# A change to a kernel

A Trainium2 kernel in raw Bass. Each change is traced through the code before it is run; then its result is given, and at the end why.

## The inputs

From the reference program:

~~~python
kernel_name = 'mk_prb_d1_jaxref_r4_ad87c6'
~~~

The reference program's inputs, by name, type and shape:

~~~text
L0_attn_x: float32 [2, 2048, 256]
L0_attn_slope_rate: float32 [8, 1, 1]
L0_attn_qkvu_w: float32 [1024, 256]
L0_attn_qkvu_b: float32 [1024]
L0_attn_out_w: float32 [256, 256]
L0_attn_out_b: float32 [256]
L0_attn_theta: float32 [8, 1, 32]
L0_ffn_w_router: float32 [256, 8]
L0_ffn_w1: float32 [8, 256, 1024]
L0_ffn_b1: float32 [8, 1024]
L0_ffn_w2: float32 [8, 1024, 256]
L0_ffn_b2: float32 [8, 256]
~~~

## The kernel

This version passes the check below. Parts that the changes do not touch are left out, as marked.

~~~python
from contextlib import ExitStack
import numpy as np
import concourse.bass as bass
from concourse import mybir
F32 = mybir.dt.float32
F16 = mybir.dt.float16
BF16 = mybir.dt.bfloat16
I32 = mybir.dt.int32
U32 = mybir.dt.uint32
ALU = mybir.AluOpType
ACT = mybir.ActivationFunctionType
AX = mybir.AxisListType
P = 128
BATCH, SEQ, D = 2, 2048, 256
HEADS, HD = 8, 32
EXPERTS, FF = 8, 1024
KC = D // P
CHUNKS = SEQ // P
TILES = BATCH * CHUNKS
FC = FF // P
SORTED = TILES + EXPERTS - 1
ROW = D + 2
# ... lines 23 to 26 left out
TWO_PI_B = float(2 * np.pi - TWO_PI_A)
ROUND = 1.5 * 2.0 ** 23
PI_IN = 3.1415925
WPIECE = 2048
PIECES = 2 * EXPERTS
KV, RT, Q, U = 0, 512, 520, 776
PCOLS = 4 * D + EXPERTS
# ... lines 34 to 40 stand in the diff
PADS = SORTED - TILES
def need(engine, sem, count):
    if not isinstance(count, int) or count > 0:
        engine.wait_ge(sem, count)
def live(t, n):
    return not isinstance(t, int) or 0 <= t < n
def steps(eng, n, lead, lag, step):
    pairs = (n - lead - PEEL) // 2
    for t in range(-lead, PEEL):
        step(t, t & 1)
    with eng.Fori(0, pairs) as k:
        step(k * 2 + PEEL, 0)
        step(k * 2 + PEEL + 1, 1)
    for t in range(PEEL + 2 * pairs, n + lag):
        step(t, t & 1)
def moe_steps(eng, lag, step, begin=None):
    assert (SORTED - MOE_PEEL) % MOE_ROWS == 0
    for t in range(MOE_PEEL):
        step(t, t)
    with eng.Fori(0, (SORTED - MOE_PEEL) // MOE_ROWS) as k:
        if begin:
            begin(k * MOE_ROWS + MOE_PEEL, MOE_PEEL)
        for u in range(MOE_ROWS):
            step(k * MOE_ROWS + MOE_PEEL + u, (MOE_PEEL + u) % MOE_ROWS)
    if begin:
        begin(SORTED, SORTED % MOE_ROWS)
    for t in range(SORTED, SORTED + lag):
        step(t, t % MOE_ROWS)
def view(t, off, cols):
    return t[:, bass.ds(off, cols)]
def build(nc, x, slope, wqkvu, bqkvu, wout, bout, theta, wexp, b1, b2, out, xn_d, sorted_d):
    ctx = ExitStack()
    with ctx:
        def sb(name, cols, dt=F32):
            return ctx.enter_context(nc.sbuf_tensor(name, [P, cols], dt))
        region = sb("region", PIECES * WPIECE)
# ... lines 77 to 80 left out
        ring = part(CHUNKS * SLOT)
        qT = part(2 * 512)
        kT_now = part(512)
        assert at[0] == CHUNKS * SLOT + STATE_AT
# ... lines 85 to 89 left out
        slots = region[:, 0:(CHUNKS + 1) * SLOT].rearrange("p (c w) -> p c w", w=SLOT)
        def state(c):
            return region[:, bass.ds(c * SLOT + STATE_AT, D)]
        assert at[0] <= PIECES * WPIECE
        xy = sb("xy", CHUNKS * D)
        stg = sb("stg", 2 * WPIECE)
# ... lines 96 to 103 left out
        bias_room = stg[0:4 * D // P, 2 * PCOLS + D:2 * PCOLS + D + 4 * P]
        bias_f = bias_room[:, 0:P]
        bias_part = [bias_room[:, P * (q + 1):P * (q + 1) + P // 2].bitcast(BF16) for q in range(3)]
        qbd = sb("qbd", 1024)
        rows_buf = sb("rows_buf", 4 * ROW)
        theta_row = stg[:, 2 * PCOLS:2 * PCOLS + D]
        moe_x = [work[:, k * D:(k + 1) * D].bitcast(F16) for k in range(2)]
        moe_h = work[:, 512:1536]
# ... lines 112 to 120 stand in the diff
        ones = sb("ones", P)
        upper = sb("upper", P)
        ones_s = sb("ones_s", P, BF16)
        bias_p = sb("bias_p", 4 * D, BF16)
        neghalf = sb("neghalf", 1)
        halfpi = sb("halfpi", 1)
        pad_row = sb("pad_row", ROW)
# ... lines 128 to 144 left out
        ssq = sb("ssq", PIECES + 1)
        tot = sb("tot", PIECES + 1)
        expo = sb("expo", PIECES + 1, I32)
        scale = sb("scale", PIECES + 1)
        inv = sb("inv", PIECES + 1)
        inv_p = sb("inv_p", 1)
        b1_cols = sb("b1_cols", EXPERTS * FC)
        b1_sq = sb("b1_sq", EXPERTS * FC)
        hsc = sb("hsc", 8 * EXPERTS)
        ps = [ctx.enter_context(nc.psum_tensor(f"bank{i}", [P, 512], F32)) for i in range(8)]
        xT_bank, kv_bank, lg_bank = (ps[0], ps[5]), (ps[1], ps[6]), (ps[2], ps[7])
        S = {}
        for n in """theta_in const_in wp_in xn_ready xT_psum xhi_ready xlo_ready kv_psum k_act v_ready lg_ready rope_k kT_psum kT_ready
            k_now v_now state_psum state_ready stat var_ready rstd_ready pad_set pad_out q_psum q_act rope_q qT_psum
            q_moved s_psum s_masked w_part w_ready u_psum o_psum o_moved z_ready ms_psum ms_ready rms_ready xb_ready
            y_psum y_ready gp_const angle tab sines mask_part rows bias_t bias_in es_ready
            route_a pad_step route_act route_pe route_b disp_tag ssq_ready tot_ready scale_step scale_ready hi_ready lo_ready
            b_late b1_sum b1_tot xt_psum moe_xhi moe_xlo h_rows_psum h_rows_ready h_psum h_ready hhi_ready hlo_ready ye_psum y_summed ye_ready
            ids_ready""".split():
            S[n] = ctx.enter_context(nc.semaphore(n))
        for n, k in (("x_in", 2), ("xn_out", 2), ("row_out", 2), ("disp_in", 4), ("disp_out", 4), ("w_in", 2),
# ... lines 166 to 171 stand in the diff
        @block.sync
# ... lines 173 to 181 stand in the diff
                    if live(i, CHUNKS):
                        g = b * CHUNKS + i
                        need(sp, S["x_in"][par], 8 * (g - par))
                        if b:
                            sp.wait_ge(S["row_out"][par], 8 * (i - par) + 16)
                        sp.dma_start(view(xy, i * D, D), x[bass.ds(g * P, P), :]).then_inc(S["x_in"][par], 16)
                    if live(t, CHUNKS):
                        g = b * CHUNKS + t
                        sp.wait_ge(S["xn_ready"], g + 1)
                        sp.dma_start(xn_d[bass.ds(g * P, P), :], xn[:, par * D:(par + 1) * D]).then_inc(S["xn_out"][par], 16)
                steps(sp, CHUNKS, 4, 0, step_a)
                def step_b(t, par, b=b):
                    i = t - 1
                    if live(i, CHUNKS):
# ... lines 196 to 205 stand in the diff
                        sp.wait_ge(S["y_ready"], g + 1)
                        need(sp, S["row_out"][par], 8 * (g - par))
                        sp.dma_start(out[bass.ds(g * P, P), :], view(xy, i * D, D)).then_inc(S["row_out"][par], 16)
                    if live(t, CHUNKS):
                        g = b * CHUNKS + t
                        need(sp, S["s_psum"], 2 * g)
                        sp.wait_ge(S["kT_ready"], (b + 1) * CHUNKS)
                        sp.dma_start(kT_now, view(ring, t * SLOT, 512)).then_inc(S["k_now"], 16)
                sp.wait_ge(S["v_ready"], (b + 1) * CHUNKS)
                if b < BATCH - 1:
                    steps(sp, CHUNKS, 0, 4, step_b)
                else:
                    load_piece(0)
                    load_piece(1)
                    for t in range(CHUNKS + 4):
                        step_b(t, t & 1)
            for slot in range(4):
                sp.wait_ge(S["disp_out"][slot], 16 * TILES // 4)
# ... lines 224 to 229 stand in the diff
                sp.dma_start(moe_rows[slot], sorted_d[bass.ds(t * P, P), :]).then_inc(S["xs_in"][slot], 16)
            moe_steps(sp, 0, load_sorted)
        @block.gpsimd
        def _(gp):
            K = S["gp_const"]
            gp.iota(ini[:, 0:CHUNKS], [[P, CHUNKS]], base=0, channel_multiplier=1).then_inc(K, 1)
            gp.wait_ge(K, 1)
# ... lines 237 to 261 left out
            gp.partition_all_reduce(tot[:, PIECES:PIECES + 1], ssq[:, PIECES:PIECES + 1], P, bass.bass_isa.ReduceOp.add).then_inc(S["tot_ready"], 1)
            def angles(c):
                gp.tensor_scalar(view(ring, c * SLOT + SIN_AT, D), theta_row, view(pos0, c, 1), None, ALU.mult).then_inc(S["angle"], 1)
# ... lines 265 to 276 left out
                angles(t)
            gp.memset(qbd[:, :], 0.0).then_inc(K, 1)
            gp.iota(tag[:, :].bitcast(I32).rearrange("p (t c) -> p t c", c=2)[:, :, 1:2], [[P, TILES], [0, 1]], base=0,
                    channel_multiplier=1).then_inc(K, 1)
            gp.iota(ini[:, :], [[P, SORTED]], base=0, channel_multiplier=0).then_inc(K, 1)
            gp.wait_ge(K, 12)
            gp.tensor_copy(starts[:, :], ini[:, :]).then_inc(K, 1)
# ... lines 284 to 289 stand in the diff
            for b in range(BATCH):
                if b:
                    for t in range(4):
                        deviation(b, t, t & 1)
                    with gp.Fori(0, (CHUNKS - 4) // 2) as k:
# ... lines 295 to 300 stand in the diff
                        w = w_now[:, (1 - par) * D:(2 - par) * D]
                        need(gp, S["o_psum"], g - 1)
                        need(gp, S["w_ready"], g)
                        gp.tensor_tensor(w, final_state, state(i + 1),
                                         ALU.subtract).then_inc(S["w_part"], 1)
                        gp.tensor_tensor(w_term, state(i), es_row[:, :], ALU.mult).then_inc(S["w_part"], 1)
                        gp.wait_ge(S["w_part"], 2 * g + 2)
# ... lines 308 to 317 stand in the diff
                        q = 1 - par
                        need(gp, S["y_ready"], g - 1)
                        gp.wait_ge(S["ms_ready"], g + 1)
                        gp.tensor_tensor(rms[:, q:q + 1], mse[:, q:q + 1], neghalf[:, :], ALU.pow).then_inc(S["rms_ready"], 1)
                    if b == BATCH - 1 and 0 < t <= CHUNKS:
                        for r in (2 * t - 2, 2 * t - 1):
                            dst = rows_buf[:, (r % 4) * ROW:(r % 4 + 1) * ROW]
                            gp.wait_ge(S["disp_in"][r % 4], 16 * (r // 4 + 1))
                            gp.tensor_copy(dst[:, D:D + 2].bitcast(U32), tag[:, 2 * r:2 * r + 2].bitcast(U32)).then_inc(S["disp_tag"], 1)
                            gp.wait_ge(S["disp_tag"], r + 1)
                            gp.indirect_dma_start(sorted_d[:, :], bass.IndirectOffsetOnAxis(ap=posi[:, r:r + 1], axis=0),
                                                  dst, None).then_inc(S["disp_out"][r % 4], 16)
                        if t <= PADS:
                            gp.wait_ge(S["pad_set"], 2)
                            gp.indirect_dma_start(sorted_d[:, :], bass.IndirectOffsetOnAxis(ap=pad_posi[:, t - 1:t], axis=0),
                                                  pad_row[:, :], None).then_inc(S["pad_out"], 16)
                gp.wait_ge(S["state_ready"], 2 * (b + 1) * CHUNKS)
                gp.wait_ge(S["rows"], 2)
                gp.wait_ge(S["const_in"], 64)
                if b < BATCH - 1:
                    steps(gp, CHUNKS, 0, 3, step_b)
                else:
                    gp.wait_ge(S["route_b"], 3)
                    for t in range(CHUNKS + 3):
# ... lines 342 to 349 stand in the diff
            for t in range(SORTED):
                slot = t % 4
                gp.wait_ge(S["ye_ready"], t + 1)
                gp.wait_ge(S["ids_ready"], t + 1)
                gp.indirect_dma_start(out[:, :], bass.IndirectOffsetOnAxis(ap=ids[:, slot:slot + 1], axis=0),
                                      moe_y[slot], None, bounds_check=last_row, oob_is_err=False,
                                      compute_op=ALU.add).then_inc(S["ye_out"][slot], 16)
            for slot in range(4):
                gp.wait_ge(S["ye_out"][slot], 16 * len(range(slot, SORTED, 4)))
        @block.scalar
        def _(act):
            C = S["const_in"]
# ... lines 362 to 366 left out
            act.dma_start(b1_cols[:, :], b1).then_inc(C, 16)
            act.wait_ge(C, 64)
            act.activation(es[:, :], slope_bc[:, :], ACT.Exp).then_inc(S["es_ready"], 1)
            act.wait_ge(S["es_ready"], 1)
            act.activation(hsc[:, 0:EXPERTS], es[:, :], ACT.Silu).then_inc(S["es_ready"], 1)
            act.wait_ge(S["wp_in"], 16)
            act.activation(w_hi, stg[:, 0:2 * PCOLS], ACT.Square, accum_out=ssq[:, PIECES:PIECES + 1]).then_inc(S["ssq_ready"], 1)
# ... lines 374 to 377 left out
            act.activation(w_hi, stg[:, 0:2 * PCOLS], ACT.Copy, scale=scale[:, PIECES:PIECES + 1]).then_inc(S["hi_ready"], 1)
            act.wait_ge(S["gp_const"], 3)
            def sines(c, par):
                r, size = angle_now[par], size_now[par]
                act.wait_ge(S["tab"], 5 * c + 5)
                act.activation(size, r, ACT.Abs).then_inc(S["sines"], 1)
                act.wait_ge(S["sines"], 3 * c + 1)
                act.activation(view(ring, c * SLOT + SIN_AT, D), r, ACT.Sin).then_inc(S["sines"], 1)
# ... lines 386 to 396 stand in the diff
                    if live(t, CHUNKS):
                        g = b * CHUNKS + t
                        act.wait_ge(S["xT_psum"], g + 1)
                        act.activation(view(ring, t * SLOT + X_AT, P).bitcast(F16), xT_bank[par][:, 0:D], ACT.Copy,
                                       scale=XS).then_inc(S["xhi_ready"], 1)
                    i = t - 1
                    if b == 0 and live(i, CHUNKS):
                        sines(i, 1 - par)
                    if live(i, CHUNKS):
# ... lines 406 to 409 left out
                        act.activation(act_k[:, q * D:(q + 1) * D], kv_bank[q][:, 0:D], ACT.Silu, scale=inv_p[:, :]).then_inc(S["k_act"], 1)
                        act.activation(view(ring, i * SLOT + V_AT, D), kv_bank[q][:, D:2 * D], ACT.Copy, scale=inv_p[:, :]).then_inc(S["v_ready"], 1)
                        act.activation(view(logits, g * EXPERTS, EXPERTS), lg_bank[q][:, 0:EXPERTS],
                                       ACT.Copy, scale=inv_p[:, :]).then_inc(S["lg_ready"], 1)
                    i = t - 2
                    if live(i, CHUNKS):
                        g = b * CHUNKS + i
                        act.wait_ge(S["kT_psum"], g + 1)
                        act.activation(view(ring, i * SLOT, 512), ps[3][:, :], ACT.Copy).then_inc(S["kT_ready"], 1)
                if b:
                    act.wait_ge(S["s_psum"], 2 * b * CHUNKS)
                    act.wait_ge(S["o_psum"], b * CHUNKS)
                    act.wait_ge(S["rope_q"], 2 * b * CHUNKS)
                else:
                    act.wait_ge(S["scale_ready"], 2)
                steps(act, CHUNKS, 0, 2, step_a)
                if b == BATCH - 1:
                    act.wait_ge(S["route_a"], 8)
                    act.activation(small[:, 320:576], small[:, 64:320], ACT.Exp).then_inc(S["route_act"], 1)
# ... lines 429 to 435 stand in the diff
                        q = 1 - par
                        act.wait_ge(S["qT_psum"], g + 1)
                        need(act, S["s_psum"], 2 * g)
                        for h in range(2):
                            act.activation(qbd[64 * h:64 * h + 64, :].rearrange("p (a h n) -> p a h n", a=4, h=2)[:, :, h, :],
                                           ps[0][64 * h:64 * h + 64, :].rearrange("p (a n) -> p a n", a=4),
                                           ACT.Copy).then_inc(S["q_moved"], 1)
                        need(act, S["o_psum"], g - 1)
                        act.activation(qT[:, q * 512:(q + 1) * 512], ps[0][:, :], ACT.Copy).then_inc(S["q_moved"], 1)
                    if live(t, CHUNKS):
                        g = b * CHUNKS + t
# ... lines 447 to 455 stand in the diff
                        act.wait_ge(S["o_psum"], g + 1)
                        need(act, S["z_ready"], 2 * g)
# ... lines 458 to 465 stand in the diff
                            act.dma_start(rows_buf[:, (r % 4) * ROW:(r % 4) * ROW + D], xn_d[r * P:(r + 1) * P, :]).then_inc(S["disp_in"][r % 4], 16)
                act.wait_ge(S["rope_k"], 2 * (b + 1) * CHUNKS)
                act.wait_ge(S["gp_const"], 10)
                if b < BATCH - 1:
                    steps(act, CHUNKS, 0, 2, step_b)
                else:
                    act.wait_ge(S["route_b"], 3)
                    for t in range(CHUNKS + 3):
                        step_b(t, t & 1)
# ... lines 475 to 482 stand in the diff
                    act.wait_ge(S["xt_psum"], t + 1)
                    need(act, S["h_rows_psum"], 2 * (t - 1))
                    act.activation(moe_x[m % 2][:, 0:D], ps[0][:, 0:D], ACT.Copy, scale=XS).then_inc(S["moe_xhi"], 1)
                i = t - 2
                if live(i, SORTED):
                    for n in range(2):
# ... lines 489 to 493 left out
                if live(i, SORTED):
                    k, r = m % 4, (m - 4) % MOE_ROWS
                    act.wait_ge(S["y_summed"], i + 1)
                    need(act, S["ye_out"][k], 4 * (i - k))
                    act.activation(moe_y[k], moe_s, ACT.Copy, scale=moe_rows[r][:, D:D + 1]).then_inc(S["ye_ready"], 1)
                i = t - 1
                if live(i, SORTED):
                    for n in range(2):
                        act.wait_ge(S["h_rows_psum"], 2 * i + n + 1)
                        need(act, S["h_psum"], 2 * i - 1 + n)
                        act.activation(moe_h_rows[:, n * 512:(n + 1) * 512], ps[1 + n][:, :],
                                       ACT.Copy).then_inc(S["h_rows_ready"], 1)
            moe_steps(act, 4, step)
        @block.vector
        def _(dve):
            v = nc.vector
            T = S["tab"]
            def reduce_angles(part, c, par):
                far, r = view(ring, c * SLOT + SIN_AT, D), angle_now[par]
                if part == 0:
                    dve.wait_ge(S["angle"], c + 1)
                    v.tensor_scalar(turns, far, float(1 / (2 * np.pi)), ROUND, ALU.mult, ALU.add).then_inc(T, 1)
                elif part == 1:
                    dve.wait_ge(T, 5 * c + 1)
                    v.tensor_scalar(turns, turns, ROUND, None, ALU.subtract).then_inc(T, 1)
                elif part == 2:
                    dve.wait_ge(T, 5 * c + 2)
                    need(dve, S["sines"], 3 * c - 3)
                    v.scalar_tensor_tensor(r, turns, -TWO_PI_A, far, ALU.mult, ALU.add).then_inc(T, 1)
                elif part == 3:
                    dve.wait_ge(T, 5 * c + 3)
                    v.scalar_tensor_tensor(r, turns, -TWO_PI_B, r, ALU.mult, ALU.add).then_inc(T, 1)
# ... lines 526 to 529 left out
            count = [0]
            def chain(ins):
                count[0] += 1
                ins.then_inc(E, 1)
                dve.wait_ge(E, count[0])
            def power(total, e, up, down, done=None):
                chain(v.tensor_scalar(e, total.bitcast(I32), 23, None, ALU.logical_shift_right))
                chain(v.tensor_scalar(e, e, 3.0, None, ALU.add))
                chain(v.tensor_scalar(e, e, 1, None, ALU.logical_shift_right))
                chain(v.tensor_scalar(up.bitcast(I32), e, -1.0, 206.0, ALU.mult, ALU.add))
                chain(v.tensor_scalar(up.bitcast(I32), up.bitcast(I32), 23, None, ALU.logical_shift_left))
                chain(v.tensor_scalar(e, e, 48.0, None, ALU.add))
                last = v.tensor_scalar(down.bitcast(I32), e, 23, None, ALU.logical_shift_left)
                if done is None:
                    chain(last)
                else:
                    last.then_inc(done, 1)
            def routing(dve):
# ... lines 548 to 564 left out
                for q in range(2):
                    dve.wait_ge(S["xn_out"][q], 8 * TILES)
                v.reduce_max(top, L, AX.X).then_inc(A, 1)
# ... lines 568 to 574 left out
                v.tensor_tensor(by_tile(pick), by_tile(pick),
                                rank.rearrange("p (a e) -> p a e", a=1).broadcast_to([P, TILES, EXPERTS]), ALU.mult).then_inc(A, 1)
                dve.wait_ge(A, 5)
                v.reduce_max(red, by_tile(pick), AX.X).then_inc(A, 1)
# ... lines 579 to 584 left out
                for e in range(EXPERTS):
                    ins = v.tensor_tensor_scan(incl[:, e * TILES:(e + 1) * TILES], one,
                                               ps[4][:, e * TILES:(e + 1) * TILES], 0.0, ALU.mult, ALU.add)
# ... lines 588 to 591 left out
                v.tensor_scalar(whole, i3[:, :, TILES - 1], float(P - 1), None, ALU.add).then_inc(A, 1)
# ... lines 593 to 599 left out
                v.tensor_tensor(incl, incl, ps[3][:, 0:TE], ALU.add).then_inc(A, 1)
# ... lines 601 to 603 left out
                v.tensor_tensor_scan(ends, one[:, 0:EXPERTS], padded, 0.0, ALU.mult, ALU.add).then_inc(A, 1)
# ... lines 605 to 607 left out
                v.tensor_tensor(i3, i3, padded.rearrange("p (e a) -> p e a", a=1).broadcast_to([P, EXPERTS, TILES]),
                                ALU.add).then_inc(A, 1)
                dve.wait_ge(A, 17)
                v.tensor_tensor(incl, incl, onehot, ALU.mult).then_inc(A, 1)
                dve.wait_ge(A, 18)
                v.reduce_sum(red, incl.rearrange("p (e t) -> p t e", e=EXPERTS), AX.X).then_inc(A, 1)
# ... lines 614 to 620 left out
                v.reduce_sum(passed, over.rearrange("p (j e) -> p j e", e=EXPERTS), AX.X).then_inc(A, 1)
                dve.wait_ge(A, 22)
                v.tensor_scalar(exp_of[:, :], passed, float(EXPERTS - 1), None, ALU.min).then_inc(S["route_b"], 1)
                v.tensor_tensor_scan(till, one[:, 0:EXPERTS], count_f, 0.0, ALU.mult, ALU.add).then_inc(F, 1)
# ... lines 625 to 627 left out
                v.tensor_tensor(before, before, count_f, ALU.add).then_inc(F, 1)
# ... lines 629 to 634 left out
                v.tensor_tensor(po, po, count_f.rearrange("p (a e) -> p a e", a=1).broadcast_to([P, PADS, EXPERTS]),
                                ALU.mult).then_inc(F, 1)
                dve.wait_ge(F, 6)
                v.reduce_sum(pad_sum[:, 0:PADS], po, AX.X).then_inc(F, 1)
                dve.wait_ge(F, 7)
                v.tensor_tensor(pad_sum[:, 0:PADS], pad_sum[:, 0:PADS], pos0[:, 0:PADS], ALU.add).then_inc(F, 1)
# ... lines 641 to 643 left out
                v.reduce_sum(red, by_tile(ex), AX.X).then_inc(A, 1)
                dve.wait_ge(A, 23)
                v.reciprocal(tag[:, 0::2], red).then_inc(S["route_b"], 1)
            def statistics(b, t, par):
                g = b * CHUNKS + t
                dve.wait_ge(S["x_in"][par], 8 * (g - par) + 16)
                v.bn_stats(st6[:, 6 * par:6 * par + 6], view(xy, t * D, D)).then_inc(S["stat"], 1)
            def variance(b, t, par):
# ... lines 652 to 655 left out
                v.tensor_scalar(vare[:, par:par + 1], mv[:, 2 * par + 1:2 * par + 2], LN_EPS, None, ALU.add).then_inc(S["var_ready"], 1)
            def rope(src, dst, c, done):
                d4 = dst.rearrange("p (h s d) -> p h s d", h=HEADS, s=2)
                s3 = src.rearrange("p (h d) -> p h d", d=HD)
                for n, at_col in enumerate((COS_AT, SIN_AT)):
                    v.tensor_tensor(d4[:, :, n, :], s3, view(ring, c * SLOT + at_col, D).rearrange("p (h d) -> p h d", d=HD),
                                    ALU.mult).then_inc(done, 1)
            dve.wait_ge(S["tot_ready"], 1)
            pr = slice(PIECES, PIECES + 1)
            power(tot[:, pr], expo[:, pr], scale[:, pr], inv[:, pr])
            v.tensor_scalar(inv_p[:, :], inv[:, pr], 1.0 / XS, None, ALU.mult).then_inc(S["scale_ready"], 1)
            dve.wait_ge(S["gp_const"], 9)
            v.tensor_scalar(ones_s[:, :], ones[:, :], scale[:, pr], XS, ALU.mult, ALU.mult).then_inc(S["scale_ready"], 1)
# ... lines 669 to 673 left out
            dve.wait_ge(S["es_ready"], 1)
            v.tensor_tensor(zT[:, 0:P], upper[:, :], ident[:, :], ALU.add).then_inc(M, 1)
            v.tensor_scalar(slope_bc[:, :], es[:, :], -1.0, None, ALU.add).then_inc(M, 1)
            dve.wait_ge(M, 2)
            for h in range(HEADS):
                ins = v.tensor_scalar(mask[:, h * P:(h + 1) * P], zT[:, 0:P], slope_bc[:, h:h + 1], 1.0, ALU.mult, ALU.add)
            ins.then_inc(S["rows"], 1)
# ... lines 681 to 686 stand in the diff
                dve.wait_ge(S["tot_ready"], k + 2)
                power(tot[:, k:k + 1], expo[:, k:k + 1], scale[:, k:k + 1], inv[:, k:k + 1], S["scale_ready"])
# ... lines 689 to 695 stand in the diff
                    i = t + 2
                    measured = live(i, CHUNKS) and not (b == 0 and isinstance(t, int) and i < 2)
                    tables = b == 0 and live(t, CHUNKS)
                    if measured:
                        statistics(b, i, par)
                    if tables:
                        reduce_angles(0, t, par)
# ... lines 703 to 705 left out
                    if live(i, CHUNKS):
# ... lines 707 to 710 left out
                        need(dve, S["xn_out"][q], 8 * (g - q))
                        v.tensor_scalar(xn[:, q * D:(q + 1) * D], view(xy, i * D, D), mv[:, 2 * q:2 * q + 1], rstd[:, q:q + 1],
                                        ALU.subtract, ALU.mult).then_inc(S["xn_ready"], 1)
# ... lines 714 to 717 left out
                    if live(t, CHUNKS):
                        g = b * CHUNKS + t
                        xh = view(ring, t * SLOT + X_AT, D).bitcast(F16)
                        dve.wait_ge(S["xhi_ready"], g + 1)
                        v.scalar_tensor_tensor(xh[:, D:2 * D], xT_bank[par][:, 0:D], XS, xh[:, 0:D],
                                               ALU.mult, ALU.subtract).then_inc(S["xlo_ready"], 1)
# ... lines 724 to 737 left out
                    if live(i, CHUNKS):
# ... lines 739 to 741 left out
                        for h in range(2):
                            lo, hi = 64 * h, 64 * h + 64
                            one = ps[4][lo:hi, :].rearrange("p (g a c) -> p g a c", g=2, a=4)[:, :, 0:4:3, 32 * h:32 * h + 32]
                            before = region[lo:hi, bass.ds(i * SLOT + STATE_AT, D)].rearrange("p (g a c) -> p g a c", g=2, a=2)[:, :, :, 32 * h:32 * h + 32]
                            after = region[lo:hi, bass.ds((i + 1) * SLOT + STATE_AT, D)].rearrange("p (g a c) -> p g a c", g=2, a=2)[:, :, :, 32 * h:32 * h + 32]
                            v.tensor_tensor(after, one, before, ALU.add).then_inc(S["state_ready"], 1)
                    if tables:
                        reduce_angles(4, t, par)
                if b:
                    dve.wait_ge(S["w_ready"], b * CHUNKS)
                    dve.wait_ge(S["qT_psum"], b * CHUNKS)
                    dve.wait_ge(S["o_psum"], b * CHUNKS)
                steps(dve, CHUNKS, 2, 2, step_a)
                if b == BATCH - 1:
                    routing(dve)
                def step_b(t, par, b=b):
                    i = t - 2
                    if live(i, CHUNKS):
                        g = b * CHUNKS + i
                        need(dve, S["o_psum"], g - 1)
                        for n in range(2):
                            dve.wait_ge(S["s_psum"], 2 * g + n + 1)
                            v.tensor_tensor(masked[:, par * 1024 + n * 512:par * 1024 + (n + 1) * 512], ps[3 + n][:, :],
                                            mask[:, n * 512:(n + 1) * 512], ALU.mult).then_inc(S["s_masked"], 1)
                    i = t - 3
                    if live(i, CHUNKS):
                        g = b * CHUNKS + i
                        q = 1 - par
# ... lines 770 to 784 stand in the diff
                        dve.wait_ge(S["o_moved"], 2 * g + 1)
                        dve.wait_ge(S["u_psum"], g + 1)
                        need(dve, S["y_psum"], g)
                        for n in range(KC):
                            v.scalar_tensor_tensor(zT[:, n * P:(n + 1) * P], ps[6][:, n * P:(n + 1) * P],
                                                   inv_p[:, :], oT[:, n * P:(n + 1) * P],
                                                   ALU.mult, ALU.mult).then_inc(S["z_ready"], 1)
                    i = t - 3
                    if live(i, CHUNKS):
                        g = b * CHUNKS + i
                        q = 1 - par
                        dve.wait_ge(S["y_psum"], g + 1)
                        dve.wait_ge(S["rms_ready"], g + 1)
# ... lines 798 to 821 stand in the diff
            power(h_tot, h_e, h_up, h_down)
            chain(v.tensor_tensor(s1, inv[:, 0:PIECES:2], h_up, ALU.mult))
            chain(v.tensor_scalar(s1, s1, 1.0 / XS, None, ALU.mult))
# ... lines 825 to 830 stand in the diff
                expert[slot] = nc.vector.value_load(exp_of[0:1, bass.ds(i, 1)], min_val=0, max_val=EXPERTS - 1)
            def begin(t, m):
                for d in (1, 2, 3, 4):
                    load_expert(t - d, (m - d) % MOE_ROWS)
            def step(t, m):
                i = t - 4
                if live(i, SORTED):
                    e, k, r = expert[(m - 4) % MOE_ROWS], m % 4, (m - 4) % MOE_ROWS
                    dve.wait_ge(S["ye_psum"], i + 1)
                    need(dve, S["ye_ready"], i)
                    v.scalar_tensor_tensor(moe_s, ps[3 + m % 2][:, 0:D], view(s2, e, 1), view(b2_rows, e * D, D),
                                           ALU.mult, ALU.add).then_inc(S["y_summed"], 1)
                    need(dve, S["ye_out"][k], 4 * (i - k))
                    v.tensor_copy(ids[:, k:k + 1], moe_rows[r][:, D + 1:D + 2].bitcast(U32)).then_inc(S["ids_ready"], 1)
                if live(t, SORTED):
                    dve.wait_ge(S["moe_xhi"], t + 1)
                    v.scalar_tensor_tensor(moe_x[m % 2][:, D:2 * D], ps[0][:, 0:D], XS, moe_x[m % 2][:, 0:D],
                                           ALU.mult, ALU.subtract).then_inc(S["moe_xlo"], 1)
                i = t - 2
                if live(i, SORTED):
                    e = expert[(m - 2) % MOE_ROWS]
                    hh = moe_hh[m % 2]
                    for n in range(2):
                        dve.wait_ge(S["h_psum"], 2 * i + n + 1)
                        need(dve, S["hlo_ready"], 2 * i)
                        bias = view(b1_cols, e * FC + 4 * n, 4).rearrange("p (f a) -> p f a", a=1).broadcast_to([P, 4, P])
                        v.scalar_tensor_tensor(moe_h[:, n * 512:(n + 1) * 512].rearrange("p (f n) -> p f n", f=4),
                                               ps[5 + n][:, :].rearrange("p (f n) -> p f n", f=4), view(s1, e, 1), bias,
                                               ALU.mult, ALU.add).then_inc(S["h_ready"], 1)
# ... lines 860 to 865 left out
            moe_steps(dve, 4, step, begin)
        @block.tensor
        def _(pe):
            mm = nc.tensor.matmul
            pe.wait_ge(S["gp_const"], 8)
            pe.wait_ge(S["const_in"], 64)
            pe.wait_ge(S["bias_in"], 64)
            pe.wait_ge(S["scale_ready"], 2)
            pe.wait_ge(S["lo_ready"], 1)
# ... lines 875 to 884 left out
            def wpair(k, lo, cols):
                return w_hi[:, k * PCOLS + lo:k * PCOLS + lo + cols], w_lo[:, k * PCOLS + lo:k * PCOLS + lo + cols]
            for b in range(BATCH):
                def step_a(t, par, b=b):
# ... lines 889 to 896 left out
                    if live(i, CHUNKS):
# ... lines 898 to 902 left out
                        split_mm(kv[:, :], [(xpair(i * SLOT + X_AT, k), wpair(k, KV, 512)) for k in range(KC)], False, True)
                        split_mm(lg[:, 0:EXPERTS], [(xpair(i * SLOT + X_AT, k), wpair(k, RT, EXPERTS)) for k in range(KC)],
                                 True, True).then_inc(S["kv_psum"], 1)
                    i = t - 2
                    if live(i, CHUNKS):
# ... lines 908 to 915 left out
                        for a in range(4):
                            ins = mm(ps[4][:, a * P:(a + 1) * P], rot[:, par * 512 + a * P:par * 512 + (a + 1) * P],
                                     view(ring, i * SLOT + V_AT + (a // 2) * P, P), start=True, stop=True)
# ... lines 919 to 928 left out
                if b == BATCH - 1:
# ... lines 930 to 935 left out
                def step_b(t, par, b=b):
# ... lines 937 to 959 left out
                    if live(t, CHUNKS):
# ... lines 961 to 963 left out
                        split_mm(ps[1 + par][:, 0:D], [(xpair(t * SLOT + X_AT, k), wpair(k, Q, D)) for k in range(KC)],
                                 False, True).then_inc(S["q_psum"], 1)
                    i = t - 2
                    if live(i, CHUNKS):
# ... lines 968 to 970 left out
                        for n in range(KC):
                            mm(ps[6][:, n * P:(n + 1) * P], bias_p[:, 768 + n * P:768 + (n + 1) * P], ones_s[:, :], start=True, stop=False)
                            ins = split_mm(ps[6][:, n * P:(n + 1) * P],
                                           [(wpair(k, U + n * P, P), xpair(i * SLOT + X_AT, k)) for k in range(KC)], False, True)
# ... lines 975 to 990 left out
                        ins.then_inc(S["o_psum"], 1)
# ... lines 992 to 1007 left out
            pe.wait_ge(S["lo_ready"], 1 + PIECES)
            pe.wait_ge(S["y_ready"], TILES)
            expert = {}
            def load_expert(i, slot):
                expert[slot] = nc.tensor.value_load(exp_of[0:1, bass.ds(i, 1)], min_val=0, max_val=EXPERTS - 1)
            def begin(t, m):
                for d in (1, 2, 3):
                    load_expert(t - d, (m - d) % MOE_ROWS)
            r16 = region[:, :].bitcast(F16)
            def step(t, m):
                if live(t, SORTED):
                    pe.wait_ge(S["xs_in"][m], 2 * (t - m) + 16)
                    need(pe, S["moe_xlo"], t)
                    for k in range(KC):
                        ins = nc.tensor.transpose(ps[0][:, k * P:(k + 1) * P], moe_rows[m][:, k * P:(k + 1) * P], ident[:, :])
                    ins.then_inc(S["xt_psum"], 1)
                i = t - 2
                if live(i, SORTED):
                    for n in range(2):
                        pe.wait_ge(S["h_rows_ready"], 2 * i + n + 1)
                        need(pe, S["h_ready"], 2 * i - 1 + n)
                        for f in range(4):
                            ins = nc.tensor.transpose(ps[5 + n][:, f * P:(f + 1) * P],
                                                      moe_h_rows[:, (4 * n + f) * P:(4 * n + f + 1) * P], ident[:, :])
                        ins.then_inc(S["h_psum"], 1)
                i = t - 1
                if live(i, SORTED):
                    if isinstance(t, int) and t <= 3:
                        load_expert(i, m - 1)
                    e = expert[(m - 1) % MOE_ROWS]
                    xh = moe_x[(m - 1) % 2]
                    pe.wait_ge(S["moe_xlo"], i + 1)
                    for n in range(2):
                        need(pe, S["h_rows_ready"], 2 * i - 1 + n)
                        pairs = [((xh[:, k * P:(k + 1) * P], xh[:, D + k * P:D + (k + 1) * P]),
                                  (view(r16, e * 4 * WPIECE + k * FF + n * 512, 512),
                                   view(r16, e * 4 * WPIECE + WPIECE + k * FF + n * 512, 512))) for k in range(KC)]
                        split_mm(ps[1 + n][:, :], pairs, True, True).then_inc(S["h_rows_psum"], 1)
                i = t - 3
                if live(i, SORTED):
                    e = expert[(m - 3) % MOE_ROWS]
# ... lines 1049 to 1051 left out
                    pairs = [((hh[:, f * P:(f + 1) * P], hh[:, 1024 + f * P:1024 + (f + 1) * P]),
                              (view(r16, (e * 4 + 2) * WPIECE + f * D, D), view(r16, (e * 4 + 3) * WPIECE + f * D, D)))
                             for f in range(FC)]
# ... lines 1055 to 1059 left out
            moe_steps(pe, 3, step, begin)
def kernel(**inputs):
# ... lines 1062 to 1070 left out
    w1 = g["L0_ffn_w1"].reshape(EXPERTS, KC, P, FF).transpose(2, 0, 1, 3).reshape(P, EXPERTS, WPIECE)
    w2 = g["L0_ffn_w2"].reshape(EXPERTS, FC, P, D).transpose(2, 0, 1, 3).reshape(P, EXPERTS, WPIECE)
    arrays = {
# ... lines 1074 to 1076 left out
        "wexp": np.stack([w1, w2], axis=2).reshape(P, -1),
        "b1": g["L0_ffn_b1"].reshape(EXPERTS, FC, P).transpose(2, 0, 1).reshape(P, -1),
# ... lines 1079 to 1085 left out
    sorted_d = nc.dram_tensor("sorted_rows", (SORTED * P, ROW), F32).ap()
    build(nc, *args, out, xn_d, sorted_d)
    r = run_bass_kernel_spmd(nc, [arrays], core_ids=[0])
    return r.results[0]["out"].reshape(BATCH, SEQ, D)
~~~

## The check

Each version is built for the chip and then run in the instruction-level simulator with its race detector on. The run must end, and the outputs must be finite and agree with the reference within bounds. A version can fail by a data race, a semaphore race, a deadlock, NaN or inf, wrong values, a read of memory that it has not written, or a refusal by the build. The simulator fills memory that was never written with NaN and refuses most reads of bytes that still belong to an earlier tile. The race detector takes semaphore waits and drains, with what follows from them, as order. Queue order serves between TensorE's matmuls and transposes, except in the row-tile case below; on another engine it does not order a compute instruction's write after an earlier compute instruction's read, whatever the distance. It also counts as data races, when nothing orders them, two engines on one PSUM bank and 32-partition quadrant, reads included; two matmuls from different row tiles of one tiling mode into one bank and quadrant; and two Pool instructions in which different Q7 cores both read or both write the same 16 partitions, the cores being counted from each operand's start partition. A wait on an engine's compute instruction covers its earlier compute instructions. Most reads of SBUF or PSUM bytes last written under another tensor's name are refused, padding included.

## Change 1, to the kernel above

~~~diff
--- before.py
+++ after.py
@@ -34,7 +34,9 @@
 XS = 256.0
 SLOT = 1792
 V_AT, X_AT, COS_AT, SIN_AT, STATE_AT = 512, 768, 1024, 1280, 1536
-PIECE_STEP = {k: -(-(k + 1) * WPIECE // SLOT) + 2 for k in range(PIECES - 2)}
+PIECE_STEP = {k: min(-(-(k + 1) * WPIECE // SLOT), CHUNKS) + 1 for k in range(PIECES - 2)}
+def pieces_of(b, step):
+    return [k for k in PIECE_STEP if b == BATCH - 1 and PIECE_STEP[k] == step]
 PEEL = 6
 MOE_PEEL = 7
 MOE_ROWS = 8
@@ -112,9 +114,9 @@
         moe_hh = [work[:, 1536 + k * 1024:2560 + k * 1024].bitcast(F16) for k in range(2)]
         moe_y = [work[:, 3584 + k * D:3840 + k * D] for k in range(4)]
         moe_s = work[:, 4608:4608 + D]
-        moe_rows = [xy[:, k * ROW:(k + 1) * ROW] for k in range(MOE_ROWS)]
-        moe_h_rows = xy[:, MOE_ROWS * ROW:MOE_ROWS * ROW + FF]
-        b2_rows = stg[:, 0:EXPERTS * D]
+        moe_rows = [xy[:, CHUNKS * D - (k + 1) * ROW:CHUNKS * D - k * ROW] for k in range(MOE_ROWS)]
+        moe_h_rows = xy[:, 0:FF]
+        b2_rows = stg[:, WPIECE:WPIECE + EXPERTS * D]
         es_row = sb("es_row", D)
         bout_row = sb("bout_row", D)
         ident = sb("ident", P)
@@ -166,6 +168,8 @@
                      ("xs_in", MOE_ROWS), ("ye_out", 4)):
             S[n] = [ctx.enter_context(nc.semaphore(f"{n}{i}")) for i in range(k)]
         block = ctx.enter_context(nc.Block())
+        def piece_in(k):
+            return xy[:, 0:WPIECE] if k == PIECES - 2 else stg[:, (k % 2 if k < PIECES - 2 else 0) * WPIECE:][:, 0:WPIECE]
         def piece_parts(k):
             p = region[:, k * WPIECE:(k + 1) * WPIECE].bitcast(F16)
             return p[:, 0:WPIECE], p[:, WPIECE:2 * WPIECE]
@@ -173,9 +177,16 @@
         def _(sp):
             sp.dma_start(stg[:, 0:2 * PCOLS], wqkvu).then_inc(S["wp_in"], 16)
             def load_piece(k):
-                sp.wait_ge(S["lo_ready"], max(k, 1))
-                sp.wait_ge(S["hi_ready"], max(k, 1))
-                sp.dma_start(stg[:, (k % 2) * WPIECE:(k % 2 + 1) * WPIECE], wexp[:, k * WPIECE:(k + 1) * WPIECE]).then_inc(S["w_in"][k % 2], 16)
+                if k < PIECES - 2:
+                    sp.wait_ge(S["lo_ready"], max(k, 1))
+                    sp.wait_ge(S["hi_ready"], max(k, 1))
+                elif k == PIECES - 2:
+                    for q in range(2):
+                        sp.wait_ge(S["row_out"][q], 8 * ((BATCH - 1) * CHUNKS + CHUNKS // 2))
+                else:
+                    sp.wait_ge(S["lo_ready"], PIECES - 2)
+                    sp.wait_ge(S["hi_ready"], PIECES - 2)
+                sp.dma_start(piece_in(k), wexp[:, k * WPIECE:(k + 1) * WPIECE]).then_inc(S["w_in"][k % 2], 16)
             for b in range(BATCH):
                 def step_a(t, par, b=b):
                     i = t + 4
@@ -196,10 +207,14 @@
                         g = b * CHUNKS + i
                         need(sp, S["o_psum"], g)
                         sp.dma_start(v_now, view(ring, i * SLOT + V_AT, D)).then_inc(S["v_now"], 16)
-                    if b == BATCH - 1:
-                        for k in range(PIECES - 2):
-                            if PIECE_STEP[k] == t - 1:
-                                load_piece(k + 2)
+                    for k in pieces_of(b, t - 2):
+                        if k + 2 < PIECES - 2:
+                            load_piece(k + 2)
+                    if b == BATCH - 1 and t == CHUNKS - 2:
+                        load_piece(PIECES - 2)
+                    for k in pieces_of(b, t - 2):
+                        if k == PIECES - 4:
+                            load_piece(PIECES - 1)
                     i = t - 4
                     if live(i, CHUNKS):
                         g = b * CHUNKS + i
@@ -224,6 +239,8 @@
             sp.wait_ge(S["pad_out"], 16 * PADS)
             for q in range(2):
                 sp.wait_ge(S["row_out"][q], 8 * TILES)
+            sp.wait_ge(S["lo_ready"], PIECES)
+            sp.wait_ge(S["hi_ready"], PIECES)
             def load_sorted(t, slot):
                 need(sp, S["ye_ready"], t - 6)
                 need(sp, S["ids_ready"], t - 6)
@@ -284,6 +301,8 @@
             gp.memset(pad_row[:, :], 0.0).then_inc(S["pad_set"], 1)
             gp.wait_ge(S["pad_set"], 1)
             gp.memset(pad_row[:, D + 1:D + 2].bitcast(I32), NOBODY).then_inc(S["pad_set"], 1)
+            gp.wait_ge(S["b1_sum"], 2)
+            gp.partition_all_reduce(hsc[:, 8:16], hsc[:, 0:8], P, bass.bass_isa.ReduceOp.add).then_inc(S["b1_tot"], 1)
             def sum_piece(k):
                 gp.wait_ge(S["ssq_ready"], k + 2)
                 gp.partition_all_reduce(tot[:, k:k + 1], ssq[:, k:k + 1], P, bass.bass_isa.ReduceOp.add).then_inc(S["tot_ready"], 1)
@@ -295,6 +314,8 @@
                         deviation(b, k * 2 + 4, 0)
                         deviation(b, k * 2 + 5, 1)
                 def step_b(t, par, b=b):
+                    for k in pieces_of(b, t - 1):
+                        sum_piece(k)
                     i = t - 1
                     if live(i, CHUNKS):
                         g = b * CHUNKS + i
@@ -308,10 +329,6 @@
                         gp.tensor_tensor(w, w, w_term, ALU.add).then_inc(S["w_ready"], 1)
                     if live(t, CHUNKS):
                         gp.tensor_tensor(view(xy, t * D, D), view(xy, t * D, D), bout_row[:, :], ALU.add).then_inc(S["xb_ready"], 1)
-                    if b == BATCH - 1:
-                        for k in range(PIECES - 2):
-                            if PIECE_STEP[k] == t:
-                                sum_piece(k)
                     i = t - 3
                     if live(i, CHUNKS):
                         g = b * CHUNKS + i
@@ -342,8 +359,6 @@
                         step_b(t, t & 1)
             for k in range(PIECES - 2, PIECES):
                 sum_piece(k)
-            gp.wait_ge(S["b1_sum"], 2)
-            gp.partition_all_reduce(hsc[:, 8:16], hsc[:, 0:8], P, bass.bass_isa.ReduceOp.add).then_inc(S["b1_tot"], 1)
             for q in range(2):
                 gp.wait_ge(S["row_out"][q], 8 * TILES)
             last_row = gp.to_reg(TILES * P - 1)
@@ -386,11 +401,11 @@
                 act.activation(view(ring, c * SLOT + COS_AT, D), size, ACT.Sin, scale=-1.0, bias=halfpi[:, 0:1]).then_inc(S["sines"], 1)
             def square_piece(k):
                 act.wait_ge(S["w_in"][k % 2], 16 * (k // 2 + 1))
-                act.activation(piece_parts(k)[0], stg[:, (k % 2) * WPIECE:(k % 2 + 1) * WPIECE], ACT.Square,
+                act.activation(piece_parts(k)[0], piece_in(k), ACT.Square,
                                accum_out=ssq[:, k:k + 1]).then_inc(S["ssq_ready"], 1)
             def high_piece(k):
                 act.wait_ge(S["scale_ready"], k + 3)
-                act.activation(piece_parts(k)[0], stg[:, (k % 2) * WPIECE:(k % 2 + 1) * WPIECE], ACT.Copy,
+                act.activation(piece_parts(k)[0], piece_in(k), ACT.Copy,
                                scale=scale[:, k:k + 1]).then_inc(S["hi_ready"], 1)
             for b in range(BATCH):
                 def step_a(t, par, b=b):
@@ -429,7 +444,6 @@
                     for q in range(2):
                         act.wait_ge(S["xn_out"][q], 8 * TILES)
                 def step_b(t, par, b=b):
-                    pieces = [k for k in range(PIECES - 2) if b == BATCH - 1 and PIECE_STEP[k] == t]
                     i = t - 1
                     if live(i, CHUNKS):
                         g = b * CHUNKS + i
@@ -447,9 +461,8 @@
                         act.wait_ge(S["q_psum"], g + 1)
                         need(act, S["rope_q"], 2 * (g - 1))
                         act.activation(act_k[:, par * D:(par + 1) * D], ps[1 + par][:, 0:D], ACT.Silu, scale=inv_p[:, :]).then_inc(S["q_act"], 1)
-                    for k in pieces:
-                        act.wait_ge(S["o_psum"], b * CHUNKS + t - 2)
-                        square_piece(k)
+                    for k in pieces_of(b, t - 1):
+                        high_piece(k)
                     i = t - 2
                     if live(i, CHUNKS):
                         g = b * CHUNKS + i
@@ -458,8 +471,9 @@
                         act.activation(oT, ps[5][:, 0:D], ACT.Copy).then_inc(S["o_moved"], 1)
                         need(act, S["ms_psum"], g)
                         act.activation(osq, ps[5][:, 0:D], ACT.Square).then_inc(S["o_moved"], 1)
-                    for k in pieces:
-                        high_piece(k)
+                    for k in pieces_of(b, t):
+                        act.wait_ge(S["o_psum"], b * CHUNKS + t - 1)
+                        square_piece(k)
                     if b == BATCH - 1 and t < CHUNKS:
                         for r in (2 * t, 2 * t + 1):
                             need(act, S["disp_out"][r % 4], 16 * (r // 4))
@@ -475,8 +489,9 @@
             act.wait_ge(S["o_psum"], TILES)
             for k in range(PIECES - 2, PIECES):
                 square_piece(k)
+            for k in range(PIECES - 2, PIECES):
                 high_piece(k)
-            act.wait_ge(S["lo_ready"], PIECES)
+            act.wait_ge(S["lo_ready"], PIECES - 1)
             act.dma_start(b2_rows, b2[0:1, :].broadcast_to([P, EXPERTS * D])).then_inc(S["b_late"], 16)
             def step(t, m):
                 if live(t, SORTED):
@@ -681,6 +696,11 @@
             v.tensor_copy(es_row[:, :].rearrange("p (h d) -> p h d", d=HD),
                           es[:, :].rearrange("p (h a) -> p h a", a=1).broadcast_to([P, HEADS, HD])).then_inc(S["rows"], 1)
             dve.wait_ge(S["rows"], 2)
+            dve.wait_ge(S["const_in"], 64)
+            dve.wait_ge(S["es_ready"], 2)
+            b1_tot, h_tot, h_up, h_down, s1, s2 = (hsc[:, a * 8:(a + 1) * 8] for a in range(1, 7))
+            chain(v.tensor_tensor(b1_sq[:, :], b1_cols[:, :], b1_cols[:, :], ALU.mult))
+            v.reduce_sum(hsc[:, 0:8], b1_sq[:, :].rearrange("p (e f) -> p e f", f=FC), AX.X).then_inc(S["b1_sum"], 2)
             dve.wait_ge(S["hi_ready"], 1)
             v.scalar_tensor_tensor(w_lo, stg[:, 0:2 * PCOLS], scale[:, pr], w_hi, ALU.mult, ALU.subtract).then_inc(S["lo_ready"], 1)
             def scale_piece(k):
@@ -689,7 +709,7 @@
             def low_piece(k):
                 hi, lo = piece_parts(k)
                 dve.wait_ge(S["hi_ready"], k + 2)
-                v.scalar_tensor_tensor(lo, stg[:, (k % 2) * WPIECE:(k % 2 + 1) * WPIECE], scale[:, k:k + 1], hi,
+                v.scalar_tensor_tensor(lo, piece_in(k), scale[:, k:k + 1], hi,
                                        ALU.mult, ALU.subtract).then_inc(S["lo_ready"], 1)
             for b in range(BATCH):
                 def step_a(t, par, b=b):
@@ -770,15 +790,13 @@
                         dve.wait_ge(S["ms_psum"], g + 1)
                         need(dve, S["rms_ready"], g - 1)
                         v.tensor_scalar(mse[:, q:q + 1], ps[6][:, D:D + 1], 1.0 / D, RMS_EPS, ALU.mult, ALU.add).then_inc(S["ms_ready"], 1)
+                    for k in pieces_of(b, t - 1):
+                        scale_piece(k)
                     if live(t, CHUNKS):
                         g = b * CHUNKS + t
                         dve.wait_ge(S["q_act"], g + 1)
                         need(dve, S["qT_psum"], g - 1)
                         rope(act_k[:, par * D:(par + 1) * D], rot[:, par * 512:(par + 1) * 512], t, S["rope_q"])
-                    if b == BATCH - 1:
-                        for k in range(PIECES - 2):
-                            if PIECE_STEP[k] == t - 1:
-                                low_piece(k)
                     i = t - 2
                     if live(i, CHUNKS):
                         g = b * CHUNKS + i
@@ -798,24 +816,19 @@
                         dve.wait_ge(S["xb_ready"], g + 1)
                         row = view(xy, i * D, D)
                         v.scalar_tensor_tensor(row, ps[7][:, 0:D], rms[:, q:q + 1], row, ALU.mult, ALU.add).then_inc(S["y_ready"], 1)
-                    if b == BATCH - 1:
-                        for k in range(PIECES - 2):
-                            if PIECE_STEP[k] == t:
-                                scale_piece(k)
+                    for k in pieces_of(b, t - 1):
+                        low_piece(k)
                 dve.wait_ge(S["state_psum"], (b + 1) * CHUNKS)
                 if b < BATCH - 1:
                     steps(dve, CHUNKS, 0, 3, step_b)
                 else:
-                    for t in range(CHUNKS + 4):
+                    for t in range(CHUNKS + 3):
                         step_b(t, t & 1)
             dve.wait_ge(S["o_psum"], TILES)
             for k in range(PIECES - 2, PIECES):
                 scale_piece(k)
-                low_piece(k)
-            b1_tot, h_tot, h_up, h_down, s1, s2 = (hsc[:, a * 8:(a + 1) * 8] for a in range(1, 7))
+            low_piece(PIECES - 2)
             h_e = expo[:, 0:EXPERTS]
-            chain(v.tensor_tensor(b1_sq[:, :], b1_cols[:, :], b1_cols[:, :], ALU.mult))
-            v.reduce_sum(hsc[:, 0:8], b1_sq[:, :].rearrange("p (e f) -> p e f", f=FC), AX.X).then_inc(S["b1_sum"], 2)
             dve.wait_ge(S["b1_tot"], 1)
             chain(v.scalar_tensor_tensor(h_tot, tot[:, 0:PIECES:2], float(D), b1_tot, ALU.mult, ALU.add))
             chain(v.tensor_scalar(h_tot, h_tot, 2.0, None, ALU.mult))
@@ -825,6 +838,7 @@
             chain(v.tensor_tensor(s2, inv[:, 1:PIECES:2], h_down, ALU.mult))
             b3 = b1_cols[:, :].rearrange("p (e f) -> p e f", f=FC)
             chain(v.tensor_tensor(b3, b3, h_up.rearrange("p (e a) -> p e a", a=1).broadcast_to([P, EXPERTS, FC]), ALU.mult))
+            low_piece(PIECES - 1)
             dve.wait_ge(S["b_late"], 16)
             expert = {}
             def load_expert(i, slot):
~~~

### Trace

1. Hunks in order.
 - `PIECE_STEP` becomes `min(ceil, CHUNKS) + 1`; `pieces_of` is new.
 - `moe_rows` moves to the top of `xy`, `moe_h_rows` to `xy[:, 0:FF]`, `b2_rows` to the upper half of `stg`.
 - `piece_in` names each piece's landing buffer: 14 in `xy[:, 0:2048]`, 15 in `stg` half 0.
 - `load_piece` gets three kinds of wait (`lo_ready`/`hi_ready`, `row_out`, `PIECES - 2`).
 - SP `step_b` issues loads at `t - 2`, piece 14 at `t == CHUNKS - 2`, piece 15 after k = 12.
 - SP waits `lo_ready` and `hi_ready` to `PIECES` before the sorted loads.
 - Pool: `b1_tot` reduce moves early, `sum_piece` goes to `t - 1`.
 - ACT: `high_piece` at `t - 1`, `square_piece` at `t`, `b2_rows` after `lo_ready` 15.
 - DVE: `b1_sum` moves early, scale and low at `t - 1`, loop one trip shorter, `low_piece(15)` late.

2. Step table. ceil((k+1)·2048/1792) gives, for k = 0..13: 2, 3, 4, 5, 6, 7, 8, 10, 11, 12, 13, 14, 15, 16. `PIECE_STEP` is therefore 3, 4, 5, 6, 7, 8, 9, 11, 12, 13, 14, 15, 16, 17. The last ACT and Pool trip is t = 18, and DVE's `range(CHUNKS + 3)` also ends at 18, so piece 13 at `t - 1 = 17` is served everywhere. SP runs to 19. No piece is dropped.

3. Does a square overwrite region slots still in use? Piece 0 at t = 3 waits `o_psum >= 16 + 2`, so chunks 0 and 1 are done, and the piece ends at column 2048 < 2·1792. Piece 6 at t = 9 waits 24, eight chunks, and ends at 14336 = 8·1792. Piece 13 at t = 17 waits 32 and ends at 28672 = 16·1792. The new wait gives the same number of finished chunks as the old `t - 2` with the later step. This closes on `act.wait_ge(S["o_psum"], b * CHUNKS + t - 1)`.

4. Does the new order cycle between engines? At t, ACT's `high_piece` waits `scale_ready`; DVE's `scale_piece` at t stands before `rope(t)` and before the wait on `o_moved` of t - 2; Pool's `sum_piece` opens trip t and needs only ACT's square from t - 1. That square needs `o_psum` of chunk t - 3, whose masked block DVE made at t - 1 and whose `w` Pool made at t - 2. No cycle shows.

5. The `b1` move. `hsc[:, 0:8]` was written by ACT's Silu; DVE now waits `es_ready` 2 and `const_in` 64 first. `chain` still counts `E` in program order. Pool waits `b1_sum` 2, and DVE reaches that without needing a later Pool result in the printed lines. It closes.

6. Buffers. Piece 14 lands on `xy` rows 0 to 7, and SP first waits `row_out[q] >= 8 * (16 + 8)` = 192. Per parity, batch 0 gives 8·16 = 128 and rows 0..7 of batch 1 give 4·16 = 64, so 192 means those rows are out. Row 8 itself waits 192 before issue, so no later row can stand in. Piece 15 reuses `stg` half 0 after `lo_ready` 14 = `w_lo` + pieces 0..12. `b2_rows` covers half 1 after `lo_ready` 15, which includes piece 13. `moe_rows` covers columns 2032 to 4096, overlapping piece 14 in its last 16 columns, and `moe_h_rows` covers 0 to 1024. SP's waits on `lo_ready` and `hi_ready` 16 cover piece 14, which is the 15th+1 low. These close.

7. Now the counts on `w_in`. `load_piece` ends with `.then_inc(S["w_in"][k % 2], 16)`, and `square_piece` waits `16 * (k // 2 + 1)`. That formula needs pieces of one parity to be loaded in rising order. SP's issue order by trip: t = 5 to 11 issue 2 to 8; t = 13 issues 9; t = 14 issues 10 (k = 8, step 12); still at t = 14, `load_piece(PIECES - 2)` issues 14; t = 15 issues 11; t = 16 issues 12; t = 17 issues 13; t = 18 issues 15.

8. Even pieces therefore arrive as 0, 2, 4, 6, 8, 10, 14, 12. The value of `w_in[0]` is 96 after six, 112 after 14 and 128 after 12. `square_piece(12)` waits 16·7 = 112, which pieces 0 to 10 and 14 already meet, with piece 12 perhaps not landed. Does another wait order it? ACT at t = 16 has `o_psum >= 31` and the earlier `scale_ready` waits; none follows from the load of 12. So ACT may read `stg` half 0 while that DMA writes it.

9. Earlier still: pieces 10 and 14 are issued back to back. Piece 14 waits only `row_out` 192, and by then `load_piece(10)` has waited `lo_ready` 10, which DVE reaches at t = 13, after row 10's `y`. Rows 6 and 7 left in SP trips 10 and 11, so the wait is no obstacle to overlap. Nothing waits for piece 10 between the two issues. `square_piece(10)` waits `w_in[0] >= 96`, and from 80 either DMA's increments can fill that. The Trainium skill's DMA page warns exactly that two DMAs in flight on one semaphore let a wait pass before the first has landed, and that one queue does not order their completion.

10. The replaced code did not have this: each `load_piece(k)` waited `lo_ready >= k`, so piece k - 2 was consumed before the next increment of its parity. That wait is gone for 14. Piece 15 is weaker too: its wait names piece 12, so 13 may still be in flight on `w_in[1]` when 15 is issued.

11. Ranking. The shared `w_in[0]` of pieces 10 and 14 comes first and does not depend on chance in the code's ordering: the wait for 96 can be met by different increments. The misnumbered wait of `square_piece(12)` follows and could show as a data race on `stg` half 0. The forecast is a semaphore race on `w_in[0]`, with a data race as the nearest alternative.

Verdict before the run: it fails with a semaphore race (chance of passing: 4 in 100).

### Result

The version failed with a semaphore race.

~~~text
SemaphoreRace: Activation (I-2392) waits for semaphore $193 w_in0 >= 96, which can be met by SP (I-552) (incremented it to 96) and also by SP (I-555) (incremented it to 112): on hardware the wait may pass after either.
~~~

## Trying a fix

Step 9 found it: SP (I-552), piece 10, and SP (I-555), piece 14, both increment w_in0, and `square_piece(10)` waits for 96. Piece 14 needs its own semaphore; so does piece 15, which shares w_in1 with piece 13. This also mends step 8's count.

~~~diff
--- before.py
+++ after.py
@@ -166,7 +166,9 @@
             S[n] = ctx.enter_context(nc.semaphore(n))
         for n, k in (("x_in", 2), ("xn_out", 2), ("row_out", 2), ("disp_in", 4), ("disp_out", 4), ("w_in", 2),
-                     ("xs_in", MOE_ROWS), ("ye_out", 4)):
+                     ("xs_in", MOE_ROWS), ("ye_out", 4), ("w_late", 2)):
             S[n] = [ctx.enter_context(nc.semaphore(f"{n}{i}")) for i in range(k)]
         block = ctx.enter_context(nc.Block())
+        def landed(k):
+            return (S["w_in"][k % 2], 16 * (k // 2 + 1)) if k < PIECES - 2 else (S["w_late"][k % 2], 16)
         def piece_in(k):
             return xy[:, 0:WPIECE] if k == PIECES - 2 else stg[:, (k % 2 if k < PIECES - 2 else 0) * WPIECE:][:, 0:WPIECE]
@@ -187,5 +189,5 @@
                     sp.wait_ge(S["lo_ready"], PIECES - 2)
                     sp.wait_ge(S["hi_ready"], PIECES - 2)
-                sp.dma_start(piece_in(k), wexp[:, k * WPIECE:(k + 1) * WPIECE]).then_inc(S["w_in"][k % 2], 16)
+                sp.dma_start(piece_in(k), wexp[:, k * WPIECE:(k + 1) * WPIECE]).then_inc(landed(k)[0], 16)
             for b in range(BATCH):
                 def step_a(t, par, b=b):
@@ -401,5 +403,5 @@
                 act.activation(view(ring, c * SLOT + COS_AT, D), size, ACT.Sin, scale=-1.0, bias=halfpi[:, 0:1]).then_inc(S["sines"], 1)
             def square_piece(k):
-                act.wait_ge(S["w_in"][k % 2], 16 * (k // 2 + 1))
+                act.wait_ge(*landed(k))
                 act.activation(piece_parts(k)[0], piece_in(k), ACT.Square,
                                accum_out=ssq[:, k:k + 1]).then_inc(S["ssq_ready"], 1)
~~~

`w_in` now carries only pieces 0 to 13, in rising order, each loaded after the piece two before it was consumed. Pieces 14 and 15 each raise a `w_late` semaphore once, to the 16 that ACT waits for. The buffers close under the printed waits. Two more semaphores should fit within the 256 on the core, of which some are reserved. The remaining risk is a second fault hidden by the first, such as a race in left-out lines or a cycle in the reordered steps. Chance of passing: 84 in 100.

The patched version passed the check.

The run confirms that the waits on these counts no longer race and that the two added semaphores fit; the patched version was not run on a chip. The patch cures the fault: each late piece has a count that only its own load can reach. It adds no wait and gives up no overlap, only two more semaphores. The part for piece 15 mends the same slip between pieces 13 and 15, but no run tested it alone.

## Why change 1 failed

A wait that is meant for some of the loads on a semaphore is sound only if each load it does not count is ordered after the wait, or after the increments that the wait counts. A wait for the total of all the loads in flight is sound too, as `const_in` at 64 is. The danger stands in the message and on the Trainium skill's DMA page: increments of two DMAs in flight on one semaphore can fill a count before the first has landed. Before the change, `load_piece(k)` waited `lo_ready >= max(k, 1)` for every piece, so piece k - 2 was consumed first. The change lets piece 14 wait only for `row_out`, which says nothing of piece 10.

By that page a chip is exposed too: ACT could square `stg` half 0 before piece 10 has fully landed (not run).

The trace in hindsight. The forecast was right. Steps 7 and 9 decided it: the issue order 10, 14, 12 and the count from 80 to 96 that either load can fill.

Step 5 leaves the lines between the DVE waits unseen; the pass of the patched version, which keeps the `b1` move, bears out that it closes. The failing run settles the doubt on `w_in0` at 96 only. Step 8's second fault, `square_piece(12)` met at 112 by pieces 10 and 14 before 12 lands, and step 10's overlap of 13 and 15 on `w_in1` were not shown by a run of their own. The patched version has neither: `w_in0` reaches 112 only with piece 12, and pieces 14 and 15 each count on a `w_late` semaphore.

To carry over. When a change reorders loads or drops a wait before one, list the issue order per semaphore. For each wait, check that its count cannot be reached without the loads it is meant for, and that every other load's increment is ordered after the wait or after the increments it counts.
